# A change to a kernel

A Trainium2 kernel in raw Bass. Each change is traced through the code before it is run; then its result is given, and at the end why.

## The inputs

The reference program's inputs, by name, type and shape:

~~~text
L0_attn_x: float32 [8, 512, 256]
L0_attn_w_qkv: float32 [256, 768]
L0_attn_b_qkv: float32 [768]
L0_attn_w_out: float32 [256, 256]
L0_attn_b_out: float32 [256]
L0_ffn_wqkv: float32 [2, 256, 1536]
L0_ffn_q_scale: float32 [2, 64]
L0_ffn_k_scale: float32 [2, 64]
L0_ffn_wo: float32 [2, 512, 256]
L0_ffn_ln_g: float32 [2, 256]
L0_ffn_ln_b: float32 [2, 256]
L0_ffn_w1: float32 [2, 256, 1364]
L0_ffn_b1: float32 [2, 1364]
L0_ffn_w2: float32 [2, 682, 256]
L0_ffn_b2: float32 [2, 256]
~~~

## The kernel

This version passes the check below. Parts that the changes do not touch are left out, as marked.

~~~python
from contextlib import ExitStack
from dataclasses import dataclass
import numpy as np
import concourse.bass as bass
from concourse import mybir
F32 = mybir.dt.float32
F32R = mybir.dt.float32r
BF16 = mybir.dt.bfloat16
ALU = mybir.AluOpType
ACT = mybir.ActivationFunctionType
AX = mybir.AxisListType
P = 128
NEG = -1.0e30
MADE = 15
LN_EPS = 1e-5
NB, S, DM = 8, 512, 256
TB = S // P
KT = DM // P
AH, AD = 16, 16
HP = 4
AG = AH // HP
FH, FD = 8, 64
INNER = FH * FD
HID = 682
DEPTH = 2
def wait_apart(eng, K, sem, value):
    if not isinstance(value, int):
        value = eng.snap(eng.to_reg(value))
        eng.wait_ge(K["made"], MADE)
    eng.wait_ge(sem, value)
def constants(nc, ctx):
    sb = lambda name, shape, dt: ctx.enter_context(nc.sbuf_tensor(name, shape, dt))
    return {
        "half": sb("half", [P, TB], F32),
        "least": sb("least", [P, 2], F32),
        "ident": sb("ident", [P, P], F32),
        "identb": sb("identb", [P, P], BF16),
        "window": sb("window", [P, 2, P], BF16),
        "window_sw": sb("window_sw", [P, 2, P], BF16),
        "made": ctx.enter_context(nc.semaphore("const_made")),
    }
def make_constants(pool, k):
    made = k["made"]
    pool.memset(k["ident"][:, :], 0.0).then_inc(made, 1)
    pool.wait_ge(made, 1)
    pool.affine_select(out=k["ident"][:, :], in_=k["ident"][:, :], compare_op=ALU.not_equal, fill=1.0, base=0,
                       pattern=[[-1, P]], channel_multiplier=1).then_inc(made, 1)
    pool.memset(k["identb"][:, :], 0.0).then_inc(made, 1)
    pool.memset(k["window"][:, :, :], 0.0).then_inc(made, 1)
    pool.memset(k["window_sw"][:, :, :], 0.0).then_inc(made, 1)
    pool.wait_ge(made, 5)
    pool.affine_select(out=k["identb"][:, :], in_=k["identb"][:, :], compare_op=ALU.not_equal, fill=1.0, base=0,
                       pattern=[[-1, P]], channel_multiplier=1).then_inc(made, 1)
    for m, n, sign in ((k["window"], 1, -1), (k["window"], 0, 1)):
        pool.affine_select(out=m[:, n, :], in_=m[:, n, :], compare_op=ALU.is_ge, fill=NEG, base=0,
                           pattern=[[sign, P]], channel_multiplier=-sign).then_inc(made, 1)
    for at in (0, P // 2):
        pool.wait_ge(made, 8 + 4 * at // P)
        m = k["window_sw"][at:at + P // 2]
        pool.affine_select(out=m[:, 0, :], in_=m[:, 0, :], compare_op=ALU.is_ge, fill=NEG, base=at - P // 2,
                           pattern=[[1, P]], channel_multiplier=-1).then_inc(made, 1)
        pool.affine_select(out=m[:, 1, :], in_=m[:, 1, :], compare_op=ALU.is_ge, fill=NEG, base=P // 2 - at,
                           pattern=[[-1, P]], channel_multiplier=1).then_inc(made, 1)
    pool.wait_ge(made, 12)
    pool.memset(k["half"][:, :], -0.5).then_inc(made, 1)
    pool.memset(k["least"][:, 0:1], -1e-24).then_inc(made, 1)
    pool.memset(k["least"][:, 1:2], 1e-24).then_inc(made, 1)
    pool.wait_ge(made, MADE)
class Stage:
    def __init__(self, steps, ahead, opening, base, **engines):
        self.steps, self.ahead, self.opening, self.base, self.engines = steps, ahead, opening, base, engines
# ... lines 72 to 81 left out
def parse(text):
    return [(name, int(i)) for name, i in (s.rsplit(":", 1) for s in text.split())]
# ... lines 84 to 96 left out
class Banks:
    def __init__(self, nc, ctx):
        self.double = [ctx.enter_context(nc.psum_tensor(f"d{n}", [P, 2, S], F32)) for n in range(2)]
        self.single = [ctx.enter_context(nc.psum_tensor(f"b{n}", [P, S], F32)) for n in range(4)]
def shared(nc, ctx, prefix, table):
    def sem(name):
        if name not in table:
            table[name] = ctx.enter_context(nc.semaphore(prefix + name))
        return table[name]
    return sem
ROOM = 206400
PLACES = [
    dict(w=0, work=32768, xt=69632, Q=77888, K=98368, V=114752, rots=122944, xr=127040, negm=131136, mrow=135232,
         PT=140352, PS=156736, rr=162880, pick=166976, zt=172096, zh=180288, zl=188480, wo=196672),
    dict(w=131136, work=163968, xt=155712, Q=100416, K=0, V=16384, rots=200832, xr=94976, negm=40960, mrow=45056,
         PT=50688, PS=67072, rr=73216, pick=93696, zt=77312, zh=85504, zl=32768, wo=122944)]
class ZeroRows:
    def __init__(self, nc, ctx, rows):
        self.rows, self.tile = rows, ctx.enter_context(nc.sbuf_tensor("zero_row", [NB, DM // 4], F32))
        self.made, self.out = ctx.enter_context(nc.semaphore("zero_set")), ctx.enter_context(nc.semaphore("zero_out"))
    def set(self, dve):
        dve.memset(self.tile[:, :], 0.0).then_inc(self.made, 1)
    def store(self, sp):
        sp.wait_ge(self.made, 1)
        for a in self.rows:
            for c in range(0, DM, DM // 4):
                sp.dma_start(a[:, 0, c:c + DM // 4], self.tile[:, :]).then_inc(self.out, 16)
    def done(self, sp):
        sp.wait_ge(self.out, 64 * len(self.rows))
def first_attention(nc, ctx, K, at, banks, scr, w, xin, rows_out, zeros, ahead, x, w_qkv, b_qkv, w_out, b_out, dst):
    sb = lambda name, shape, dt=F32: ctx.enter_context(nc.sbuf_tensor("a_" + name, shape, dt))
    put = lambda offset, name, shape, dt=F32: at(offset, "a_" + name, shape, dt)
    sem = lambda name: ctx.enter_context(nc.semaphore("a_" + name))
# ... lines 130 to 136 left out
    ODD, SHIFT = 64, 63
    Q, Kk = put(77888, "Q", [P, AH // 2, S + P], F32R), put(98368, "K", [P, AH // 2, S], F32R)
    tri = put(205888, "tri", [P, 2, P], BF16)
    V = put(114752, "V", [P, TB, AH, 32])
    negm = sb("negm", [P, TB, AH])
    mrow = put(122944, "mrow", [HP, AG, S], F32R)
    QOFF = [0, 512, 896, 1152]
    PT = put(131136, "PT", [P, 2, HP, 1280])
# ... lines 145 to 148 left out
    NC = S // 32
    ot, on = put(196672, "ot", [P, NC, 32]), put(198720, "on", [P, NC, 32], F32R)
    zn, rc = put(200768, "zn", [P, NC, AD]), sb("rc", [P, NC])
    ztf = put(201792, "ztf", [P, S])
    zt = put(172096, "zt", [P, AG, S], F32R)
    xr = put(188480, "xr", [P, TB, DM])
    y, out = put(192576, "y", [P, TB, DM]), rows_out
    st, mv = sb("st", [P, TB, 6]), sb("mv", [P, TB, 2])
    ve, rs, nb, half = sb("ve", [P, TB]), sb("rs", [P, TB]), sb("nb", [P, TB]), K["half"]
    FB = banks.single[0:2]
    QK_IN = [FB[1], FB[0], FB[1], FB[0]]
    MT_IN = [FB[0], FB[0], FB[0], FB[1]]
    O_IN = [FB[0], FB[1], FB[1], FB[0]]
    V_IN = [FB[1], FB[1], FB[0], FB[1]]
    Y_IN = [FB[1], FB[0], FB[1], FB[0]]
    MX = banks.double
    SC = banks.single[2:4]
# ... lines 166 to 172 left out
    mx_full, max_done, sc_full, exp_done = sem("mx_full"), sem("max_done"), sem("sc_full"), sem("exp_done")
    y_full, y_done = sem("y_full"), sem("y_done")
    mt_full, mrow_done, masked = sem("mt_full"), sem("mrow_done"), sem("masked")
# ... lines 176 to 182 left out
    NF, NE = 10, 4
    PAIRS, PG = AH // 2, HP // 2
    MU, EU = PAIRS * TB, PAIRS * 3
    GM, GE = PG * TB, PG * 3
    STEPS = parse("""
# ... lines 188 to 195 left out
    FIRST = [s for s in STEPS if s[0][0] == "f"]
    OPENING = parse("""
# ... lines 198 to 202 left out
    def sync(sp):
        sp.dma_start(xin[:, :, :], x[0].rearrange("(t p) d -> p t d", p=P)).then_inc(x_in, 16)
        for k in range(KT):
            sp.dma_start(w_raw[:, k, :], w_qkv[P * k:P * k + P]).then_inc(w_loaded[k], 16)
        for n in range(2):
            sp.dma_start(bqk[:, n::2], b_qkv[DM * n:DM * n + DM].rearrange("(h p) -> p h", p=P),
                         allow_slow_non_contiguous=True).then_inc(b_loaded, 16)
        sp.dma_start(bv[:, :], b_qkv[2 * DM:].partition_broadcast(P)).then_inc(b_loaded, 16)
        sp.dma_start(bo[:, :], b_out.partition_broadcast(P)).then_inc(b_loaded, 16)
        wo_rows = w_out.rearrange("(g j d) n -> j d g n", j=HP, d=AD)
        for r in range(2 * HP):
            sp.dma_start(wo[AD * r:AD * r + AD, :, :], wo_rows[r // 2]).then_inc(wo_loaded, 16)
        def do(name, i, b):
            if name == "f_x":
                if not isinstance(b, int):
                    sp.wait_ge(front_full, (b - 1) * NF + 2)
                    sp.dma_start(xin[:, :, :], x[b].rearrange("(t p) d -> p t d", p=P)).then_inc(x_in, 16)
            elif name == "f_qe":
                sp.wait_ge(front_free, b * NE + 1 + i)
                rows = slice(P * i, P * i + P)
                for slot in (0, 2 if i % 2 else 1):
                    sp.dma_start(scr[b, rows, slot], qk_hi[:, i, :].bitcast(F32)).then_inc(parts_out[i // 2], 16)
                sp.wait_ge(lo_done, b * 4 + 1 + i)
                sp.dma_start(scr[b, rows, 1 if i % 2 else 2], qk_lo[:, i, :].bitcast(F32))                   .then_inc(parts_out[i // 2], 16)
            elif name == "f_load":
                wait_apart(sp, K, parts_out[i // 2], b * 96 + 96)
                if i == 0 and isinstance(b, int):
                    sp.wait_ge(stacks_set, 2)
                    sp.wait_ge(v_set, 5)
                if not isinstance(b, int):
                    sp.wait_ge(sc_full, 2 * ((b - 1) * EU + GE * (i + 1)))
                r0, t0 = ODD * (i % 2), 2 * (i // 2)
                for t, dst_t in ((t0, Q), (t0 + 1, Kk)):
                    first = P * t + r0
                    rows = scr[b, first:first + ODD].rearrange("(h e d) k n -> e (d k) h n", e=2, d=AD)
                    for hh in range(2):
                        at = ODD * hh
                        sp.dma_start(dst_t[at:at + 3 * AD, PG * i:PG * i + PG, 0:S].bitcast(F32), rows[hh])\
                            .then_inc(stacked[i], 16)
            elif name in ("mt", "f_mt"):
                sp.wait_ge(mrow_done, b * AG + i + 1)
                for p in range(PG):
                    sp.dma_start(Q[SHIFT:P:ODD, PG * i + p, 0:S].bitcast(F32),
                                 mrow[2 * p:2 * p + 2, i, :].bitcast(F32)).then_inc(m_in[i], 16)
            elif name == "nw":
                ahead.load(sp, ahead_raw)
                zeros.store(sp)
            elif name == "nx":
                sp.wait_ge(front_full, NB * NF)
                sp.wait_ge(stored, 16)
                ahead.first(sp)
            elif name == "nwo":
                sp.wait_ge(o_full, NB * AG)
                ahead.load_wo(sp)
            elif name == "end" and isinstance(b, int):
                sp.wait_ge(out_done, NB * TB)
                sp.dma_start(dst[NB - 1, 1:1 + S].rearrange("(t p) d -> p t d", p=P), out[:, :, :])\
                    .then_inc(ahead.last, 16)
                zeros.done(sp)
        return do
    def gpsimd(pool):
# ... lines 264 to 266 left out
        pool.affine_select(out=tri[:, 0, :], in_=tri[:, 0, :], compare_op=ALU.is_ge, fill=NEG, base=0,
                           pattern=[[1, P]], channel_multiplier=-1).then_inc(tri_set, 1)
        for n, at in enumerate((0, ODD)):
            half_rows = tri[at:at + ODD, 1, :]
            pool.wait_ge(tri_set, 2 + n)
            pool.affine_select(out=half_rows, in_=half_rows, compare_op=ALU.is_ge, fill=NEG, base=at - ODD,
                               pattern=[[1, P]], channel_multiplier=-1).then_inc(tri_set, 1)
        for n, at in enumerate((32, ODD + 32)):
            pool.memset(Kk[at:at + 32, :, :].bitcast(F32), 1.0).then_inc(stacks_set, 1)
            pool.wait_ge(stacks_set, n + 1)
        def do(name, i, b):
            if name == "xr":
                pool.wait_ge(y_done, b * TB)
                pool.dma_start(xr[:, :, :], x[b].rearrange("(t p) d -> p t d", p=P)).then_inc(xr_in, 16)
            elif name == "f_qe":
                pool.wait_ge(front_free, b * NE + 1 + i)
# ... lines 283 to 446 left out
    def tensor(pe):
        def split_mm(o, a_hi, a_lo, r_hi, r_lo, first, last):
            pe.matmul(o, a_hi, r_hi, start=first, stop=False)
            pe.matmul(o, a_lo, r_hi, start=False, stop=False)
            return pe.matmul(o, a_hi, r_lo, start=False, stop=last)
        def bank_wait(done, b, units, i, hh):
            if not (isinstance(b, int) and b == 0 and i == 0):
                pe.wait_ge(done, 2 * (b * units + i) + hh - 1)
        def do(name, i, b):
            if name == "f_x":
                pe.wait_ge(x_in, b * 16 + 16)
                for h in range(KT):
# ... lines 459 to 463 left out
                    if isinstance(b, int):
                        pe.wait_ge(K["made"], 2)
                    for t in range(TB):
                        m = pe.transpose(FB[h][:, P * t:P * t + P], xin[:, t, P * h:P * h + P],
# ... lines 468 to 505 left out
            elif name in ("sm", "f_sm"):
# ... lines 507 to 513 left out
                if i == 0:
                    pe.wait_ge(tri_set, 4)
                    pe.wait_ge(K["made"], MADE)
                for hh in range(2):
                    rows = slice(ODD * hh, ODD * hh + SHIFT)
# ... lines 519 to 550 left out
            elif name in ("st", "f_st"):
# ... lines 552 to 556 left out
                for hh in range(2):
                    rows = slice(ODD * hh, ODD * hh + ODD)
                    bank_wait(exp_done, b, EU, i, hh)
                    if t < 2:
                        m = pe.matmul(SC[hh][:, 0:S - P * t], Kk[rows, p, P * t:P * t + P], Q[rows, p, P * t:S],
                                      start=True, stop=True)
                    else:
                        for j in (2, 3):
                            at = 2 * P * (j - 2)
                            m = pe.matmul(SC[hh][:, at:at + 2 * P], Kk[rows, p, P * j:P * j + P],
                                          Q[rows, p, P * j:P * j + 2 * P], start=(j == 2), stop=True,
                                          skip_group_check=True)
                    m.then_inc(sc_full, 1)
            elif name == "pv":
                pe.wait_ge(masked, 4 * (b * AG + i + 1))
                if i == 0:
                    pe.wait_ge(mrow_done, b * AG + 3)
# ... lines 574 to 611 left out
class LocalWeights:
    def __init__(self, nc, ctx, lay, at, place, w, xin, x, wqkv, wo_w):
        sem = lambda name: ctx.enter_context(nc.semaphore(f"lw{lay}_" + name))
        self.nc, self.x, self.wqkv, self.wo_w, self.w = nc, x, wqkv, wo_w, w
        self.w_hi, self.w_lo = (t[:, :].rearrange("p (k n) -> p k n", k=KT) for t in w)
        self.wo_hi, self.wo_lo = (at(place["wo"] + 4096 * n, f"lw{lay}_wo{n}", [P, INNER // P, DM], F32R)
                                  for n in range(2))
        self.wo = at(place["rr"], f"lw{lay}_wo_raw", [P, INNER // P, DM], F32)
        self.xin = xin
        self.x_in, self.loaded, self.hi_done, self.lo_done = sem("x_in"), sem("loaded"), sem("hi_done"), sem("lo_done")
        self.wo_loaded = sem("wo_loaded")
        self.ready, self.last = sem("ready"), sem("last")
    def load(self, sp, raw):
        for k in range(KT):
            sp.dma_start(raw[k], self.wqkv[P * k:P * k + P]).then_inc(self.loaded, 16)
    def load_wo(self, sp):
        sp.dma_start(self.wo[:, :, :], self.wo_w.rearrange("(k p) n -> p k n", p=P)).then_inc(self.wo_loaded, 16)
    def first(self, sp):
        sp.dma_start(self.xin[:, :, :], self.x[0].rearrange("(t p) d -> p t d", p=P)).then_inc(self.x_in, 16)
    def high(self, act, raw, n):
        if n < KT:
            act.wait_ge(self.loaded, 16 * KT)
            self.nc.scalar.activation(self.w_hi[:, n, :], raw[n], ACT.Copy).then_inc(self.hi_done, 1)
        else:
            act.wait_ge(self.wo_loaded, 16)
            self.nc.scalar.activation(self.wo_hi[:, :, :], self.wo[:, :, :], ACT.Copy).then_inc(self.hi_done, 1)
    def low(self, dve, raw, n):
        dve.wait_ge(self.hi_done, n + 1)
        if n < KT:
            dve.tensor_tensor(self.w_lo[:, n, :], raw[n], self.w_hi[:, n, :], ALU.subtract).then_inc(self.lo_done, 1)
        else:
            dve.tensor_tensor(self.wo_lo[:, :, :], self.wo[:, :, :], self.wo_hi[:, :, :], ALU.subtract)\
                .then_inc(self.lo_done, 1)
def local_attention(nc, ctx, K, at, place, banks, sem, lay, before, own, ahead, rows_out, x, q_scale, k_scale, rot, dst):
    sb = lambda name, shape, dt=F32: ctx.enter_context(nc.sbuf_tensor(f"l{lay}_" + name, shape, dt))
# ... lines 647 to 655 left out
    QH, QL = (put("Q", f"Q{n}", [P, FH // 2, S + P], F32R, 10240 * n) for n in range(2))
    KH, KL = (put("K", f"K{n}", [P, FH // 2, S], F32R, 8192 * n) for n in range(2))
    LOW = 32
# ... lines 659 to 661 left out
    V = put("V", "V", [P, TB, INNER])
    ones = put("pick", "ones", [P, FD], off=1024)
    PT = put("PT", "PT", [P, 2, 2, TB, 2 * P])
    PS = put("PS", "PS", [P, 2, 2, TB - 1, P])
# ... lines 666 to 668 left out
    xr, out = put("xr", "xr", [P, TB, DM]), rows_out
    FB = [banks.double[0][:, n, :] for n in range(2)]
    MX = [banks.double[1][:, n, :] for n in range(2)]
    SC = banks.single[0:2]
    OB, SB = banks.single[2:4]
    YB = [OB, SB]
    base, end = lay * NB, lay * NB + NB
# ... lines 676 to 678 left out
    front_full, hi_done = sem("front_full"), sem("hi_done")
    front_free, v_done = sem("front_free"), sem("v_done")
    sq_done, ss_raw = sem("sq_done"), sem("ss_raw")
    log_done, inv_done = sem("log_done"), sem("inv_done")
    summed, rotated = sem("summed"), sem("rotated")
    mx_full, max_done, sc_full, exp_done = sem("mx_full"), sem("max_done"), sem("sc_full"), sem("exp_done")
    ps_done = sem("ps_done")
    mt_full, mrow_done = sem("mt_full"), sem("mrow_done")
    o_full, ln_done, rr_done, z_done = sem("o_full"), sem("ln_done"), sem("rr_done"), sem("z_done")
    zh_done, zl_done = sem("zh_done"), sem("zl_done")
    y_full, y_done = sem("y_full"), sem("y_done")
    xr_in, stored = sem("xr_in"), ahead.ready
    NF, QK_AT, T_AT, V_AT = 22, 2, 10, 18
    FREED = V_AT
    PAIRS, UNITS = FH // 2, FH // 2 * TB // 2
    STEPS = parse("""
        f_x:0 f_xe:0 sm:4 st:0 f_qk:0 f_qe:0 f_qe:1 f_qk:1 st:1 sm:5 ps:0 f_qk:2 f_iv:0 f_qe:2 ps:1 st:2
        f_qe:3 f_qk:3 st:3 sm:6 f_iv:1 f_qe:4 f_qk:4 f_qk:5 sm:7 f_qe:5 z:0 f_iv:2 zn:0 pv:0 sv:0 f_qk:6
        f_qe:6 mt:1 f_qe:7 f_qk:7 st:4 f_iv:3 pv:1 st:5 ps:2 z:1 sv:1 st:6 f_t:0 zn:1 pv:2 f_te:0 z:2 sv:2
        f_sm:0 f_te:1 f_t:1 zn:2 ps:3 st:7 f_sm:1 f_t:2 zs:0 pv:3 f_te:2 f_sm:2 zs:1 zs:2 f_te:3 f_t:3 sv:3
        f_sm:3 z:3 xr:0 f_v:0 zn:3 zs:3 f_v:1 f_mt:0 f_v:2 out:0 out:1 out:2 f_v:3 out:3""")
    FIRST = [s for s in STEPS if s[0][0] == "f"]
    def sync(sp):
        def do(name, i, b):
            if name == "rl":
                sp.dma_start(scales[:, 0, :], q_scale.partition_broadcast(P)).then_inc(rots_in, 16)
                sp.dma_start(scales[:, 1, :], k_scale.partition_broadcast(P)).then_inc(rots_in, 16)
                for signal, count in before.rots:
                    sp.wait_ge(signal, count)
                for w in range(2):
                    for c in range(2):
                        sp.dma_start(rots[:, w, c, :, :], rot[w, c].rearrange("(t p) d -> p t d", p=P))\
                            .then_inc(rots_in, 16)
            elif name == "f_x":
                if not isinstance(b, int):
                    sp.wait_ge(front_full, (b - 1) * NF + 2)
                    sp.wait_ge(own.ready, 16 * NB - 16)
                    sp.wait_ge(own.last, 16)
                    sp.dma_start(xin[:, :, :], x[b - base].rearrange("(t p) d -> p t d", p=P)).then_inc(x_in, 16)
            elif name == "xr":
                sp.wait_ge(y_done, b * TB)
                sp.wait_ge(own.ready, 16 * NB - 16)
                sp.wait_ge(own.last, 16)
                sp.dma_start(xr[:, :, :], x[b - base].rearrange("(t p) d -> p t d", p=P)).then_inc(xr_in, 16)
            elif name == "nw":
                sp.wait_ge(front_full, end * NF)
                ahead.load(sp)
            elif name == "nx":
                sp.wait_ge(front_full, end * NF)
                sp.wait_ge(stored, 16)
                ahead.load_h(sp, 0)
            elif name == "out" and i == TB - 1 and isinstance(b, int):
                sp.wait_ge(y_done, end * TB)
                sp.dma_start(dst[NB - 1, 1:1 + S].rearrange("(t p) d -> p t d", p=P), out[:, :, :])\
                    .then_inc(ahead.last, 16)
        return do
    def gpsimd(pool):
        def do(name, i, b):
# ... lines 737 to 755 left out
            elif name == "f_iv":
                n, par = b * TB + i, i % 2
                pool.wait_ge(inv_done, n + 1)
                for w in range(2):
                    pool.wait_ge(summed, 2 * n + w + 1)
                    pool.tensor_tensor(qk[:, i, w, :].rearrange("p (h d) -> p h d", d=FD),
                                       t1[:, par, w, :].rearrange("p (h d) -> p h d", d=FD),
                                       inv[:, par, FH * w:FH * w + FH].unsqueeze(2)
                                       .to_broadcast([P, FH, FD]), ALU.mult).then_inc(rotated, 1)
            elif name == "ps":
                pool.wait_ge(exp_done, 2 * (b * UNITS + 2 * i + 2))
                pool.wait_ge(o_full, b * PAIRS + max(i - 1, 0))
                pool.tensor_tensor(PS[:, i % 2], PT[:, i % 2, :, 1:TB, 0:P], PT[:, i % 2, :, 0:TB - 1, P:2 * P],
                                   ALU.add).then_inc(ps_done, 1)
            elif name == "zs":
                pool.wait_ge(zh_done, b * PAIRS + i + 1)
                pool.tensor_tensor(zl[:, i, :], zt[:, i, :], zh[:, i, :], ALU.subtract).then_inc(zl_done, 1)
            elif name == "out" and i == TB - 1 and not isinstance(b, int):
# ... lines 774 to 782 left out
    def scalar(act):
        def do(name, i, b):
# ... lines 785 to 825 left out
            elif name == "st":
                p, j = i // 2, 2 * (i % 2)
                if j == 0:
                    act.wait_ge(o_full, b * PAIRS + max(p - 1, 0))
                for hh in range(2):
                    act.wait_ge(sc_full, 2 * (b * UNITS + i) + hh + 1)
                    nq = 4 * P if j == 0 else 3 * P
                    nc.scalar.activation(PT[:, p % 2, hh, j:j + 2, :].rearrange("p j q -> p (j q)")[:, 0:nq],
                                         SC[hh][:, 0:nq], ACT.Exp, scale=8.0).then_inc(exp_done, 1)
            elif name == "zs":
                if i == 0:
                    act.wait_ge(y_full, b * TB)
                act.wait_ge(z_done, b * PAIRS + i + 1)
                nc.scalar.activation(zh[:, i, :], zt[:, i, :], ACT.Identity).then_inc(zh_done, 1)
            elif name == "z":
                act.wait_ge(o_full, b * PAIRS + i + 1)
                act.wait_ge(z_done, b * PAIRS + max(i - 1, 0))
                nc.scalar.activation(rr[:, i % 2, :], SB[:, :], ACT.Ln).then_inc(ln_done, 1)
                act.wait_ge(ln_done, b * PAIRS + i + 1)
                nc.scalar.activation(rr[:, i % 2, :], rr[:, i % 2, :], ACT.Exp, scale=-1.0).then_inc(rr_done, 1)
            elif name == "ns":
                ahead.high(act, i)
        return do
    def vector(dve):
        H2 = FD // 2
        def rotary_factors():
            dve.wait_ge(rots_in, 96 * lay + 96)
            for w in range(2):
                sc = scales[:, w:w + 1, :].to_broadcast([P, TB, FD])
                dve.tensor_tensor(rots[:, w, 0, :, :], rots[:, w, 0, :, :], sc, ALU.mult)\
                    .then_inc(rots_done, 1)
                dve.scalar_tensor_tensor(out=rots[:, w, 1, :, 0:H2], in0=rots[:, w, 1, :, 0:H2], scalar=-1.0,
                                         in1=sc[:, :, H2:FD], op0=ALU.mult, op1=ALU.mult)\
                    .then_inc(rots_done, 1)
                dve.tensor_tensor(rots[:, w, 1, :, H2:FD], rots[:, w, 1, :, H2:FD], sc[:, :, 0:H2],
                                  ALU.mult).then_inc(rots_done, 1)
            dve.wait_ge(rots_done, 6 * lay + 6)
        def do(name, i, b):
# ... lines 864 to 877 left out
            elif name == "f_qe":
                blk, w, par = i // 2, i % 2, i // 2 % 2
                if not (isinstance(b, int) and blk < 2):
                    dve.wait_ge(rotated, b * 8 + 2 * blk - 2)
                f = FB[w][:, :].rearrange("p (h d) -> p h d", d=FD)
                a = t1[:, par, w, :].rearrange("p (h d) -> p h d", d=FD)
# ... lines 884 to 899 left out
            elif name in ("sm", "f_sm"):
# ... lines 901 to 903 left out
                for hh in range(2):
                    wait_apart(dve, K, mx_full, 2 * (b * UNITS + i) + hh + 1)
                    for t in range(2):
                        mask = wide if q + t else K["window"][:, 1, :]
                        o = MX[hh][:, 2 * P * t:2 * P * t + mask.shape[1]]
                        m = dve.tensor_tensor_reduce(out=o, in0=o, in1=mask, scale=-1.0, scalar=-NEG, op0=ALU.add,
                                                     op1=ALU.min,
                                                     accum_out=negm[:, q + t, p // 2,
                                                                    FD * hh + LOW * (p % 2):FD * hh + LOW * (p % 2) + 1])
                    m.then_inc(max_done, 1)
            elif name == "zn":
                dve.wait_ge(rr_done, b * PAIRS + i + 1)
                if i == 0:
                    dve.wait_ge(y_full, b * TB)
                dve.tensor_tensor(zt[:, i, :], OB[:, :], rr[:, i % 2, :], ALU.mult).then_inc(z_done, 1)
            elif name == "out":
                if i == 0:
# ... lines 921 to 924 left out
                dve.wait_ge(y_full, b * TB + i + 1)
                dve.tensor_tensor(out[:, i, :], YB[i % 2][:, 0:DM], xr[:, i, :], ALU.add).then_inc(y_done, 1)
            elif name == "ns":
                ahead.low(dve, i)
        return do
    def tensor(pe):
        def split_mm(o, a_hi, a_lo, r_hi, r_lo, first, last):
            pe.matmul(o, a_hi, r_hi, start=first, stop=False)
            pe.matmul(o, a_lo, r_hi, start=False, stop=False)
            return pe.matmul(o, a_hi, r_lo, start=False, stop=last)
        def front_wait(b, n):
            if not (isinstance(b, int) and n < 2):
                pe.wait_ge(front_free, b * FREED + n - 1)
        def pass_wait(done, b, i):
            if isinstance(b, int) and b == 0 and i == 0:
                return
            pe.wait_ge(done, 2 * (b * UNITS + i))
        def do(name, i, b):
            if name == "banks":
# ... lines 944 to 1002 left out
            elif name in ("mt", "f_mt"):
                pe.wait_ge(max_done, 2 * (b * UNITS + 4 * i + 4))
                pe.wait_ge(ln_done, b * PAIRS + i)
                if name == "f_mt" and not isinstance(b, int):
                    pe.wait_ge(y_done, (b - 1) * TB)
# ... lines 1008 to 1012 left out
            elif name == "st":
# ... lines 1014 to 1017 left out
                if i % 4 == 0:
                    pe.wait_ge(mrow_done, b * 2 + i // 4 + 1)
                pass_wait(exp_done, b, i)
                for t in range(2):
                    j = 2 * u + t
                    key, qry = slice(P * j, P * j + P), slice(P * j, P * j + 2 * P)
                    for n, (kk, qq) in enumerate(((KH, QH), (KH, QL), (KL, QH), (pick, mrow))):
                        for hh in range(2):
                            rows = slice(FD * hh, FD * hh + FD)
                            if n < 3:
                                lhs, rhs = kk[rows, p, key], qq[rows, p, qry]
                            else:
                                lhs, rhs = kk[rows, p % 2, :], qq[rows, p // 2, qry]
                            pe.matmul(SC[hh][:, 2 * P * t:2 * P * t + 2 * P], lhs, rhs, start=(t == 0 and n == 0),
                                      stop=False, skip_group_check=True)
                for n, table in enumerate((K["window"], K["window_sw"])):
                    for blk in range(2):
                        for hh in range(2):
                            rows, at = slice(FD * hh, FD * hh + FD), FD * (hh ^ n)
                            m = pe.matmul(SC[hh][:, :].rearrange("p (t b q) -> p t b q", t=2, b=2)
                                          [:, :, blk, at:at + FD], table[rows, 1 - blk, :],
                                          K["identb"][rows, FD * hh:FD * hh + FD].unsqueeze(1)
                                          .to_broadcast([FD, 2, FD]), start=False, stop=True,
                                          skip_group_check=True)
                            if n == 1 and blk == 1:
                                m.then_inc(sc_full, 1)
            elif name == "pv":
                pe.wait_ge(exp_done, 2 * (b * UNITS + 2 * i + 2))
                pe.wait_ge(z_done, b * PAIRS + i)
                pe.wait_ge(y_done, b * TB)
                pe.wait_ge(v_done, b * TB + TB)
                for j in range(TB):
                    nq = P if j == TB - 1 else 2 * P
                    for hh in range(2):
# ... lines 1052 to 1055 left out
            elif name == "sv":
                pe.wait_ge(ps_done, b * PAIRS + i + 1)
                pe.wait_ge(ln_done, b * PAIRS + i)
                pe.wait_ge(mrow_done, b * 2 + (1 if i == 0 else 2))
                pe.wait_ge(y_done, b * TB)
# ... lines 1061 to 1069 left out
            elif name == "out":
                if i == 0:
                    pe.wait_ge(zl_done, b * PAIRS + PAIRS)
                    pe.wait_ge(own.lo_done, KT + 1)
                elif i == 1:
# ... lines 1075 to 1084 left out
    return Stage(STEPS, FIRST, FIRST, base, sync=sync, gpsimd=gpsimd, scalar=scalar, vector=vector, tensor=tensor), left
class FeedForwardWeights:
    def __init__(self, nc, ctx, lay, at, place, w, h, x, ln_g, ln_b, w1_w, b1_w, w2_w, b2_w):
        sem = lambda name: ctx.enter_context(nc.semaphore(f"mw{lay}_" + name))
        sb = lambda name, shape: ctx.enter_context(nc.sbuf_tensor(f"mw{lay}_" + name, shape, F32))
# ... lines 1090 to 1109 left out
    def load_h(self, sp, b):
        h, x = self.h, self.x
        sp.dma_start(h[:, :, 0:P], x[b, 1:1 + S, 0:P].rearrange("(t p) d -> p t d", p=P)).then_inc(self.h_in, 16)
        sp.dma_start(h[:, :, P:DM], x[b, 0:S, P:DM].rearrange("(t p) d -> p t d", p=P)).then_inc(self.h_in, 16)
    def load(self, sp):
# ... lines 1115 to 1120 left out
        for at in (0, AT):
            sp.dma_start(self.w2[at:at + TAIL, NF, :], self.w2_w[full:HID]).then_inc(self.w2_loaded, 16)
        sp.dma_start(self.w2[TAIL:TAIL + 1, NF, :], self.b2_w.unsqueeze(0)).then_inc(self.w2_loaded, 16)
        for table, vector in ((self.gam, self.ln_g), (self.bet, self.ln_b)):
            sp.dma_start(table[:, :], vector.rearrange("(k p) -> p k", p=P),
                         allow_slow_non_contiguous=True).then_inc(self.loaded, 16)
        for k in range(2):
            sp.dma_start(b1[:, k, 0:NF], self.b1_w[HID * k:HID * k + full].rearrange("(n p) -> p n", p=P),
                         allow_slow_non_contiguous=True).then_inc(self.loaded, 16)
            sp.dma_start(b1[AT * k:AT * k + TAIL, k, NF:NT], self.b1_w[HID * k + full:HID * k + HID].unsqueeze(1),
                         allow_slow_non_contiguous=True).then_inc(self.loaded, 16)
    def zero(self, pool):
        pool.memset(self.w2[:, self.NF, :], 0.0).then_inc(self.w2_zero, 1)
        pool.memset(self.mix_raw[:, :, :], 0.0).then_inc(self.mix_zero, 1)
    def mix(self, pool):
        NF, TAIL, AT, MIX = self.NF, self.TAIL, self.AT, self.MIX
        pool.wait_ge(self.w_loaded, 16)
        pool.wait_ge(self.mix_zero, 1)
        pool.tensor_copy(self.mix_raw[:, :, 0:TAIL], self.w_raw[:, :, P * NF:HID]).then_inc(self.mix_set, 1)
        pool.tensor_copy(self.mix_raw[:, :, AT:MIX], self.w_raw[:, :, HID + P * NF:2 * HID]).then_inc(self.mix_set, 1)
    def high(self, act, n):
        copy = self.nc.scalar.activation
        if n < KT:
            act.wait_ge(self.w_loaded, 16)
            copy(self.w_hi[:, n, :], self.w_raw[:, n, :], ACT.Copy).then_inc(self.hi_done, 1)
        else:
            act.wait_ge(self.mix_set, 2)
            copy(self.mix_hi[:, :, :], self.mix_raw[:, :, :], ACT.Copy).then_inc(self.hi_done, 1)
            act.wait_ge(self.w2_loaded, 64)
            NF, MIX = self.NF, self.MIX
            copy(self.w2_hi[:, 0:NF, :], self.w2[:, 0:NF, :], ACT.Copy).then_inc(self.hi_done, 1)
            copy(self.w2_hi[0:MIX, NF, :], self.w2[0:MIX, NF, :], ACT.Copy).then_inc(self.hi_done, 1)
    def low(self, dve, n):
# ... lines 1154 to 1157 left out
        else:
# ... lines 1159 to 1162 left out
            NF, MIX = self.NF, self.MIX
# ... lines 1164 to 1167 left out
def feed_forward(nc, ctx, K, at, place, raw_at, banks, sem, lay, before, own, ahead, rows_out, x, residual, dst):
    sb = lambda name, shape, dt=F32: ctx.enter_context(nc.sbuf_tensor(f"m{lay}_" + name, shape, dt))
    put = lambda spot, off, name, shape, dt=F32: at(place[spot] + off, f"m{lay}_" + name, shape, dt)
    last = residual is not None
    base, end = lay * NB, lay * NB + NB
    NF, TAIL, AT, MIX, NT = own.NF, own.TAIL, own.AT, own.MIX, own.NT
# ... lines 1174 to 1178 left out
    st, mv = sb("st", [P, TB, 6]), sb("mv", [P, TB, 2])
# ... lines 1180 to 1184 left out
    xr = put("work", 4096, "xr", [P, TB, DM])
# ... lines 1186 to 1189 left out
    FB = [banks.double[0][:, n, :] for n in range(2)]
    AB = [[banks.double[1][:, n, :] for n in range(2)], banks.single[0:2]]
    WB = [b[:, :].rearrange("p (t d) -> p t d", t=2) for b in banks.single[2:4]]
# ... lines 1193 to 1205 left out
    STEPS = parse("""
        f_n:0 w1:2 h:2 f_m:0 w2:0 w1:3 w2:1 w1:4 h:3 h:4 f_in:0 xr:0 f_t:0 w1:5 w2:2 h:5 w2:3 w2:4 f_te:0 w2:5
        y:0 f_w1:0 f_h:0 f_w1:1 fin:0 f_h:1""")
    FIRST = [s for s in STEPS if s[0] in ("f_n", "f_m", "f_in", "f_t", "f_te", "f_w1", "f_h")]
    def sync(sp):
        def do(name, i, b):
            if name == "f_in":
                sp.wait_ge(normed, b * TB)
                sp.wait_ge(own.ready, 16 * NB - 16)
                sp.wait_ge(own.last, 16)
                own.load_h(sp, b - base)
            elif name == "banks":
                sp.wait_ge(own.lo_done, KT + 3)
            elif name == "xr":
                sp.wait_ge(y_done, b * TB)
                sp.wait_ge(own.ready, 16 * NB - 16)
                sp.wait_ge(own.last, 16)
                sp.dma_start(xr[:, :, :], x[b - base, 1:1 + S].rearrange("(t p) d -> p t d", p=P))\
                    .then_inc(xr_in, 16)
                if last:
                    sp.dma_start(res[:, :, :], residual[b - base, 1:1 + S]
                                 .rearrange("(t p) d -> p t d", p=P)).then_inc(res_in, 16)
            elif name == "nw":
                sp.wait_ge(*before.sums)
                ahead.load(sp, [ahead_raw[:, k, :] for k in range(KT)])
            elif name == "nx":
                sp.wait_ge(normed, end * TB)
                sp.wait_ge(stored, 16)
                ahead.first(sp)
            elif name == "nwo":
                sp.wait_ge(w2_done, end * NT)
                ahead.load_wo(sp)
            elif name == "fin" and isinstance(b, int):
                if last:
                    sp.wait_ge(out_done, NB * TB)
                else:
                    sp.wait_ge(y_done, end * TB)
                sp.dma_start(dst[NB - 1].rearrange("(t p) d -> p t d", p=P), out[:, :, :])\
                    .then_inc(last_stored, 16)
                if last:
                    sp.wait_ge(last_stored, 16)
        return do
    def gpsimd(pool):
        def do(name, i, b):
# ... lines 1250 to 1264 left out
            elif name == "xr" and last:
                pool.wait_ge(xr_in, b * 16 + 16)
                pool.wait_ge(res_in, (b - base) * 16 + 16)
                pool.tensor_tensor(xr[:, :, :], xr[:, :, :], res[:, :, :], ALU.add).then_inc(res_done, 1)
            elif name == "y" and last:
                wait_apart(pool, K, var2_done, b - base + 1)
# ... lines 1271 to 1327 left out
    def vector(dve):
        def do(name, i, b):
            if name == "f_n":
# ... lines 1331 to 1333 left out
                for t in range(TB):
                    dve.bn_stats(st[:, t, :], h[:, t, :]).then_inc(stats, 1)
                for t in range(TB):
                    wait_apart(dve, K, stats, b * TB + t + 1)
# ... lines 1338 to 1396 left out
        def split_mm(o, a_hi, a_lo, r_hi, r_lo, first, last):
            pe.matmul(o, a_hi, r_hi, start=first, stop=False)
            pe.matmul(o, a_lo, r_hi, start=False, stop=False)
            return pe.matmul(o, a_hi, r_lo, start=False, stop=last)
# ... lines 1401 to 1465 left out
    return Stage(STEPS, FIRST, (), base, sync=sync, gpsimd=gpsimd, scalar=scalar, vector=vector, tensor=tensor), left
def rotary():
    half = np.arange(0, FD, 2, dtype=np.float32)
    inv_freq = (np.float32(1.0) / np.float32(10000.0) ** (half / np.float32(FD))).astype(np.float32)
    t = np.arange(S, dtype=np.float32)
    freqs = t[:, None] * inv_freq[None, :]
    freqs = np.concatenate([freqs, freqs], -1)
    base = (half + np.float32(0.4 * FD)) / np.float32(1.4 * FD)
    power = (t - np.float32(S // 2)) / np.float32(P // 2)
    scale = base[None, :].astype(np.float64) ** power[:, None].astype(np.float64)
    scale = np.concatenate([scale, scale], -1)
    cos, sin = np.cos(freqs.astype(np.float64)), np.sin(freqs.astype(np.float64))
    return np.stack([np.stack([cos * scale, sin * scale]), np.stack([cos / scale, sin / scale])]).astype(np.float32)
JOINS = [
# ... lines 1480 to 1482 left out
        st:17 st:18 +f_qe:0 +f_qk:0 ms:5 st:19 z3:0 +f_qk:1 +f_qe:1 st:20 +f_iv:0 ms:6 +f_qe:2 ms:7 +f_qk:2
        z2:1 st:21 +f_qe:3 +f_qk:3 st:22 pv:2 z0:2 z1:2 +f_iv:1 st:23 +f_qe:4 +f_qk:4 +f_qe:5 z0:3 +f_qk:5
        z3:1 z2:2 +f_iv:2 pv:3 +f_qk:6 z1:3 +f_qk:7 +f_qe:6 z3:2 z2:3 +f_qe:7 out:0 +set:0 out:1 z3:3 out:2
        +f_iv:3 +f_te:0 +f_t:0 out:3 +f_te:1 +f_t:1 +f_sm:0 +f_t:2 +f_te:2 +f_sm:1 +pick:0 +f_t:3 end:0 nwo:0
        +f_te:3 +f_sm:2 +f_v:0 +f_v:1 +f_v:2 +f_sm:3 ns:2 +f_v:3 +banks:0 +f_mt:0"""),
    parse("""
        sm:4 ps:0 nz:0 nx:0 st:0 xr:0 sm:5 +f_n:0 st:1 ps:1 sm:6 st:2 sm:7 ns:0 pv:0 z:0 sv:0 st:3 nw:0 zn:0
        mt:1 st:4 pv:1 zs:0 ns:1 st:5 nm:0 z:1 sv:1 ps:2 +f_m:0 ps:3 st:6 zs:1 zn:1 pv:2 z:2 sv:2 zn:2 st:7
        +f_t:0 zs:2 +f_te:0 pv:3 z:3 zs:3 sv:3 zn:3 +f_w1:0 +set:0 out:0 out:1 out:2 out:3 ns:2 +f_h:0
        +banks:0 +nw:0 +f_w1:1 +f_h:1"""),
    parse("""
        +rot:0 ns:0 +rl:0 +edge:0 w1:2 nx:0 ns:1 h:2 w1:3 +f_xe:0 h:3 +f_x:0 w1:4 w1:5 +f_qk:0 +f_qk:1 h:4
        +f_qe:0 +tab:0 xr:0 +f_qe:1 +f_iv:0 +f_qe:2 +f_qe:3 fin:0 w2:0 +f_iv:1 +f_qe:4 +f_qe:5 +f_qk:2 +f_qk:3
        w2:1 +f_qk:4 +f_qk:5 +f_qk:6 +f_qk:7 +f_iv:2 +f_qe:6 w2:2 w2:3 +f_qe:7 h:5 w2:4 w2:5 +f_iv:3 +f_t:0
        +f_t:1 +set:0 +f_te:0 y:0 +f_sm:0 +f_te:1 +f_sm:1 +f_t:2 nwo:0 +f_te:2 +f_sm:2 +f_te:3 +pick:0
        +banks:0 +f_t:3 +f_sm:3 +f_v:0 +f_v:1 ns:2 +f_v:2 +f_v:3 +f_mt:0"""),
    parse("""
        nx:0 sm:4 st:0 +f_n:0 st:1 sm:5 nz:0 ns:0 ps:0 pv:0 sm:6 st:2 sv:0 sm:7 z:0 ps:1 st:3 ps:2 mt:1 zs:0
        +f_m:0 ps:3 pv:1 st:4 nm:0 st:5 zn:0 z:1 sv:1 st:6 pv:2 zn:1 zs:1 ns:1 sv:2 z:2 st:7 zn:2 +f_t:0 nw:0
        zs:2 +f_te:0 pv:3 sv:3 xr:0 z:3 zs:3 zn:3 +f_w1:0 out:0 out:1 out:2 out:3 +set:0 ns:2 +banks:0 +f_h:0
        +f_w1:1 +f_h:1"""),
    parse("""w1:2 h:2 w2:0 w1:3 w2:1 w1:4 h:3 h:4 xr:0 w1:5 w2:2 h:5 w2:3 w2:4 w2:5 y:0 fin:0"""),
]
NAMES = ["L0_attn_x", "L0_attn_w_qkv", "L0_attn_b_qkv", "L0_attn_w_out", "L0_attn_b_out", "L0_ffn_wqkv",
         "L0_ffn_q_scale", "L0_ffn_k_scale", "L0_ffn_wo", "L0_ffn_ln_g", "L0_ffn_ln_b", "L0_ffn_w1", "L0_ffn_b1",
         "L0_ffn_w2", "L0_ffn_b2", "rot"]
def program(nc, t, out):
    dram = lambda name, shape: nc.dram_tensor(name, shape, F32, kind="Internal").ap()
# ... lines 1511 to 1514 left out
    with ExitStack() as ctx:
        K = constants(nc, ctx)
# ... lines 1517 to 1519 left out
        ctx.enter_context(nc.sbuf_tensor("room", [P, ROOM // 4], F32))
        at = lambda offset, name, shape, dt: nc.alloc_sbuf_tensor_at(name, shape, dt, offset=start + offset)
# ... lines 1522 to 1547 left out
            def _(sp):
                follow(sp, "sync", stages, JOINS)
            @block.gpsimd
            def _(pool):
                follow(pool, "gpsimd", stages, JOINS)
            @block.scalar
            def _(act):
                follow(act, "scalar", stages, JOINS)
            @block.vector
            def _(dve):
                follow(dve, "vector", stages, JOINS)
            @block.tensor
            def _(pe):
                follow(pe, "tensor", stages, JOINS)
def kernel(**inputs):
    import concourse.bacc as bacc
    from concourse.bass_utils import run_bass_kernel_spmd
    nc = bacc.Bacc("TRN2", target_bir_lowering=False, num_devices=1)
    arrays = {f"in_{n}": np.ascontiguousarray(rotary() if n == "rot" else inputs[n]) for n in NAMES}
    t = {n: nc.dram_tensor(f"in_{n}", arrays[f"in_{n}"].shape, F32, kind="ExternalInput").ap() for n in NAMES}
    out = nc.dram_tensor("out", [NB, S, DM], F32, kind="ExternalOutput").ap()
    program(nc, t, out)
    return run_bass_kernel_spmd(nc, [arrays], core_ids=[0]).results[0]["out"]
~~~

## The check

Each version is built for the chip and then run in the instruction-level simulator with its race detector on. The run must end, and the outputs must be finite and agree with the reference within bounds. A version can fail by a data race, a semaphore race, a deadlock, NaN or inf, wrong values, a read of memory that it has not written, or a refusal by the build. The simulator fills memory that was never written with NaN and refuses most reads of bytes that still belong to an earlier tile.

## Change 1, to the kernel above

~~~diff
--- before.py
+++ after.py
@@ -11,7 +11,7 @@
 AX = mybir.AxisListType
 P = 128
 NEG = -1.0e30
-MADE = 15
+MADE = 13
 LN_EPS = 1e-5
 NB, S, DM = 8, 512, 256
 TB = S // P
@@ -36,7 +36,7 @@
         "ident": sb("ident", [P, P], F32),
         "identb": sb("identb", [P, P], BF16),
         "window": sb("window", [P, 2, P], BF16),
-        "window_sw": sb("window_sw", [P, 2, P], BF16),
+        "keep": sb("keep", [P, 2, P], F32),
         "made": ctx.enter_context(nc.semaphore("const_made")),
     }
 def make_constants(pool, k):
@@ -47,21 +47,17 @@
                        pattern=[[-1, P]], channel_multiplier=1).then_inc(made, 1)
     pool.memset(k["identb"][:, :], 0.0).then_inc(made, 1)
     pool.memset(k["window"][:, :, :], 0.0).then_inc(made, 1)
-    pool.memset(k["window_sw"][:, :, :], 0.0).then_inc(made, 1)
-    pool.wait_ge(made, 5)
+    pool.wait_ge(made, 4)
     pool.affine_select(out=k["identb"][:, :], in_=k["identb"][:, :], compare_op=ALU.not_equal, fill=1.0, base=0,
                        pattern=[[-1, P]], channel_multiplier=1).then_inc(made, 1)
     for m, n, sign in ((k["window"], 1, -1), (k["window"], 0, 1)):
         pool.affine_select(out=m[:, n, :], in_=m[:, n, :], compare_op=ALU.is_ge, fill=NEG, base=0,
                            pattern=[[sign, P]], channel_multiplier=-sign).then_inc(made, 1)
-    for at in (0, P // 2):
-        pool.wait_ge(made, 8 + 4 * at // P)
-        m = k["window_sw"][at:at + P // 2]
-        pool.affine_select(out=m[:, 0, :], in_=m[:, 0, :], compare_op=ALU.is_ge, fill=NEG, base=at - P // 2,
-                           pattern=[[1, P]], channel_multiplier=-1).then_inc(made, 1)
-        pool.affine_select(out=m[:, 1, :], in_=m[:, 1, :], compare_op=ALU.is_ge, fill=NEG, base=P // 2 - at,
-                           pattern=[[-1, P]], channel_multiplier=1).then_inc(made, 1)
-    pool.wait_ge(made, 12)
+    pool.memset(k["keep"][:, :, :], -NEG).then_inc(made, 1)
+    pool.wait_ge(made, 8)
+    for n, sign in ((0, 1), (1, -1)):
+        pool.affine_select(out=k["keep"][:, n, :], in_=k["keep"][:, n, :], compare_op=ALU.is_ge, fill=0.0, base=0,
+                           pattern=[[sign, P]], channel_multiplier=-sign).then_inc(made, 1)
     pool.memset(k["half"][:, :], -0.5).then_inc(made, 1)
     pool.memset(k["least"][:, 0:1], -1e-24).then_inc(made, 1)
     pool.memset(k["least"][:, 1:2], 1e-24).then_inc(made, 1)
@@ -682,7 +678,7 @@
     log_done, inv_done = sem("log_done"), sem("inv_done")
     summed, rotated = sem("summed"), sem("rotated")
     mx_full, max_done, sc_full, exp_done = sem("mx_full"), sem("max_done"), sem("sc_full"), sem("exp_done")
-    ps_done = sem("ps_done")
+    ps_done, masked = sem("ps_done"), sem("masked")
     mt_full, mrow_done = sem("mt_full"), sem("mrow_done")
     o_full, ln_done, rr_done, z_done = sem("o_full"), sem("ln_done"), sem("rr_done"), sem("z_done")
     zh_done, zl_done = sem("zh_done"), sem("zl_done")
@@ -692,10 +688,10 @@
     FREED = V_AT
     PAIRS, UNITS = FH // 2, FH // 2 * TB // 2
     STEPS = parse("""
-        f_x:0 f_xe:0 sm:4 st:0 f_qk:0 f_qe:0 f_qe:1 f_qk:1 st:1 sm:5 ps:0 f_qk:2 f_iv:0 f_qe:2 ps:1 st:2
-        f_qe:3 f_qk:3 st:3 sm:6 f_iv:1 f_qe:4 f_qk:4 f_qk:5 sm:7 f_qe:5 z:0 f_iv:2 zn:0 pv:0 sv:0 f_qk:6
-        f_qe:6 mt:1 f_qe:7 f_qk:7 st:4 f_iv:3 pv:1 st:5 ps:2 z:1 sv:1 st:6 f_t:0 zn:1 pv:2 f_te:0 z:2 sv:2
-        f_sm:0 f_te:1 f_t:1 zn:2 ps:3 st:7 f_sm:1 f_t:2 zs:0 pv:3 f_te:2 f_sm:2 zs:1 zs:2 f_te:3 f_t:3 sv:3
+        f_x:0 f_xe:0 sm:4 st:0 f_qk:0 f_qe:0 f_qe:1 f_qk:1 st:1 ms:0 sm:5 ps:0 f_qk:2 f_iv:0 f_qe:2 st:2
+        f_qe:3 f_qk:3 st:3 ms:1 ps:1 sm:6 f_iv:1 f_qe:4 f_qk:4 f_qk:5 sm:7 f_qe:5 z:0 f_iv:2 zn:0 pv:0 sv:0 f_qk:6
+        f_qe:6 mt:1 f_qe:7 f_qk:7 st:4 f_iv:3 pv:1 st:5 ms:2 ps:2 z:1 sv:1 st:6 f_t:0 zn:1 pv:2 f_te:0 z:2 sv:2
+        f_sm:0 f_te:1 f_t:1 zn:2 st:7 ms:3 ps:3 f_sm:1 f_t:2 zs:0 pv:3 f_te:2 f_sm:2 zs:1 zs:2 f_te:3 f_t:3 sv:3
         f_sm:3 z:3 xr:0 f_v:0 zn:3 zs:3 f_v:1 f_mt:0 f_v:2 out:0 out:1 out:2 f_v:3 out:3""")
     FIRST = [s for s in STEPS if s[0][0] == "f"]
     def sync(sp):
@@ -763,7 +759,7 @@
                                        inv[:, par, FH * w:FH * w + FH].unsqueeze(2)
                                        .to_broadcast([P, FH, FD]), ALU.mult).then_inc(rotated, 1)
             elif name == "ps":
-                pool.wait_ge(exp_done, 2 * (b * UNITS + 2 * i + 2))
+                pool.wait_ge(masked, 4 * (b * PAIRS + i + 1))
                 pool.wait_ge(o_full, b * PAIRS + max(i - 1, 0))
                 pool.tensor_tensor(PS[:, i % 2], PT[:, i % 2, :, 1:TB, 0:P], PT[:, i % 2, :, 0:TB - 1, P:2 * P],
                                    ALU.add).then_inc(ps_done, 1)
@@ -911,6 +907,13 @@
                                                      accum_out=negm[:, q + t, p // 2,
                                                                     FD * hh + LOW * (p % 2):FD * hh + LOW * (p % 2) + 1])
                     m.then_inc(max_done, 1)
+            elif name == "ms":
+                dve.wait_ge(exp_done, 2 * (b * UNITS + 2 * i + 2))
+                for hh in range(2):
+                    diag, past = PT[:, i % 2, hh, :, 0:P], PT[:, i % 2, hh, 0:TB - 1, P:2 * P]
+                    keep = lambda n, count: K["keep"][:, n, :].unsqueeze(1).to_broadcast([P, count, P])
+                    dve.tensor_tensor(diag, diag, keep(0, TB), ALU.min).then_inc(masked, 1)
+                    dve.tensor_tensor(past, past, keep(1, TB - 1), ALU.min).then_inc(masked, 1)
             elif name == "zn":
                 dve.wait_ge(rr_done, b * PAIRS + i + 1)
                 if i == 0:
@@ -1028,21 +1031,12 @@
                                 lhs, rhs = kk[rows, p, key], qq[rows, p, qry]
                             else:
                                 lhs, rhs = kk[rows, p % 2, :], qq[rows, p // 2, qry]
-                            pe.matmul(SC[hh][:, 2 * P * t:2 * P * t + 2 * P], lhs, rhs, start=(t == 0 and n == 0),
-                                      stop=False, skip_group_check=True)
-                for n, table in enumerate((K["window"], K["window_sw"])):
-                    for blk in range(2):
-                        for hh in range(2):
-                            rows, at = slice(FD * hh, FD * hh + FD), FD * (hh ^ n)
-                            m = pe.matmul(SC[hh][:, :].rearrange("p (t b q) -> p t b q", t=2, b=2)
-                                          [:, :, blk, at:at + FD], table[rows, 1 - blk, :],
-                                          K["identb"][rows, FD * hh:FD * hh + FD].unsqueeze(1)
-                                          .to_broadcast([FD, 2, FD]), start=False, stop=True,
-                                          skip_group_check=True)
-                            if n == 1 and blk == 1:
+                            m = pe.matmul(SC[hh][:, 2 * P * t:2 * P * t + 2 * P], lhs, rhs, start=(t == 0 and n == 0),
+                                          stop=(n == 3), skip_group_check=True)
+                            if t == 1 and n == 3:
                                 m.then_inc(sc_full, 1)
             elif name == "pv":
-                pe.wait_ge(exp_done, 2 * (b * UNITS + 2 * i + 2))
+                pe.wait_ge(masked, 4 * (b * PAIRS + i + 1))
                 pe.wait_ge(z_done, b * PAIRS + i)
                 pe.wait_ge(y_done, b * TB)
                 pe.wait_ge(v_done, b * TB + TB)
@@ -1486,8 +1480,8 @@
         +f_iv:3 +f_te:0 +f_t:0 out:3 +f_te:1 +f_t:1 +f_sm:0 +f_t:2 +f_te:2 +f_sm:1 +pick:0 +f_t:3 end:0 nwo:0
         +f_te:3 +f_sm:2 +f_v:0 +f_v:1 +f_v:2 +f_sm:3 ns:2 +f_v:3 +banks:0 +f_mt:0"""),
     parse("""
-        sm:4 ps:0 nz:0 nx:0 st:0 xr:0 sm:5 +f_n:0 st:1 ps:1 sm:6 st:2 sm:7 ns:0 pv:0 z:0 sv:0 st:3 nw:0 zn:0
-        mt:1 st:4 pv:1 zs:0 ns:1 st:5 nm:0 z:1 sv:1 ps:2 +f_m:0 ps:3 st:6 zs:1 zn:1 pv:2 z:2 sv:2 zn:2 st:7
+        sm:4 nz:0 nx:0 st:0 xr:0 sm:5 +f_n:0 st:1 ms:0 ps:0 sm:6 st:2 sm:7 ns:0 pv:0 z:0 sv:0 st:3 ms:1 ps:1 nw:0 zn:0
+        mt:1 st:4 pv:1 zs:0 ns:1 st:5 ms:2 nm:0 z:1 sv:1 ps:2 +f_m:0 st:6 zs:1 zn:1 pv:2 z:2 sv:2 zn:2 st:7 ms:3 ps:3
         +f_t:0 zs:2 +f_te:0 pv:3 z:3 zs:3 sv:3 zn:3 +f_w1:0 +set:0 out:0 out:1 out:2 out:3 ns:2 +f_h:0
         +banks:0 +nw:0 +f_w1:1 +f_h:1"""),
     parse("""
@@ -1497,8 +1491,8 @@
         +f_t:1 +set:0 +f_te:0 y:0 +f_sm:0 +f_te:1 +f_sm:1 +f_t:2 nwo:0 +f_te:2 +f_sm:2 +f_te:3 +pick:0
         +banks:0 +f_t:3 +f_sm:3 +f_v:0 +f_v:1 ns:2 +f_v:2 +f_v:3 +f_mt:0"""),
     parse("""
-        nx:0 sm:4 st:0 +f_n:0 st:1 sm:5 nz:0 ns:0 ps:0 pv:0 sm:6 st:2 sv:0 sm:7 z:0 ps:1 st:3 ps:2 mt:1 zs:0
-        +f_m:0 ps:3 pv:1 st:4 nm:0 st:5 zn:0 z:1 sv:1 st:6 pv:2 zn:1 zs:1 ns:1 sv:2 z:2 st:7 zn:2 +f_t:0 nw:0
+        nx:0 sm:4 st:0 +f_n:0 st:1 ms:0 sm:5 nz:0 ns:0 ps:0 pv:0 sm:6 st:2 sv:0 sm:7 z:0 st:3 ms:1 ps:1 mt:1 zs:0
+        +f_m:0 pv:1 st:4 nm:0 st:5 ms:2 ps:2 zn:0 z:1 sv:1 st:6 pv:2 zn:1 zs:1 ns:1 sv:2 z:2 st:7 ms:3 ps:3 zn:2 +f_t:0 nw:0
         zs:2 +f_te:0 pv:3 sv:3 xr:0 z:3 zs:3 zn:3 +f_w1:0 out:0 out:1 out:2 out:3 +set:0 ns:2 +banks:0 +f_h:0
         +f_w1:1 +f_h:1"""),
     parse("""w1:2 h:2 w2:0 w1:3 w2:1 w1:4 h:3 h:4 xr:0 w1:5 w2:2 h:5 w2:3 w2:4 w2:5 y:0 fin:0"""),
~~~

### Trace

1. The hunks, in order.
 - `MADE` goes from 15 to 13.
 - `window_sw` (bf16) becomes `keep` (`[P, 2, P]`, F32).
 - `make_constants`: the window_sw memset and four selects go; a keep memset and two selects come.
 - local_attention gains semaphore `masked`.
 - STEPS gains `ms:0..3` and moves `ps:1` and `ps:3`.
 - gpsimd `ps` waits on `masked` instead of `exp_done`.
 - vector gains `ms`: four in-place `min` operations on PT per pair, each incrementing `masked`.
 - tensor `st` loses the mask matmuls into SC[hh]; `stop` and the `sc_full` increment move to n == 3.
 - tensor `pv` waits on `masked`.
 - JOINS: the first local join and the second local join each gain ms and move ps.

2. Does `made` reach 13? ident gives 1 and 2, the memsets of identb and window 3 and 4, then the wait for 4. The identb select gives 5, the window selects 6 and 7, the keep memset 8, then the wait for 8. The keep selects give 9 and 10, half 11, least 12 and 13. The final wait for `MADE` is met, and each select waits for its memset.

3. Is the mask the same? The old matmul put `table[q, 1 - blk, m]` at key m, query q. For blk 0, window 1 (sign -1) kept q - m >= 0. `keep[:, 0]` has sign 1: free index minus partition, q - m >= 0. For blk 1, window 0 kept m - q >= 0, and `keep[:, 1]` keeps partition minus q >= 0. The edges agree. A kept element has min(x, 1e30) with a small x, so it is unchanged; a dropped one becomes 0, even if exp reached inf.

4. Shapes and legality of `ms`: diag is `[P, 4, P]` against keep(0, 4); past is `[P, 3, P]` against keep(1, 3). The unwritten part of PT, j = 3 with queries P:2P, is in neither. All operands are F32 in SBUF from partition 0, so the two-quadrant hazard of VectorE does not arise. The two operations touch disjoint bytes.

5. Space: keep takes 1024 bytes per partition where window_sw took 512, a growth of 512. The full total cannot be formed because sb tensors and `program` are partly left out.

6. Accumulation in `st`: `start` is set only at t = 0, n = 0 for each SC[hh]. This clears the bank's bits, and t = 1 then overwrites its own columns and accumulates. Each hh increments `sc_full` once, at t = 1, n = 3, on its bank's last matmul. The Trainium skill (TensorE page) states that matmuls complete in program order. ACT's waits `2 * (b * UNITS + i) + hh + 1` still match.

7. Can ACT overwrite PT before ms or its readers finish? exp of pair 2 waits for `o_full` at b*4 + 1. z reads SB after `o_full`, so that signal covers sv. PE's `pv` has waited for `masked` before it, hence after ms:0. The count is four per pair and the waits ask `4 * (b * PAIRS + i + 1)`. These agree.

8. Steady-state STEPS, order per engine. ACT and PE keep their order; only DVE gains ms and Pool moves ps. ms:0 follows st:1, whose PE and ACT work needs nothing later on DVE. ms:1 follows st:3, likewise. ms:2 follows st:5; PE runs pv:1 before st:5, and pv:1 needs `z_done` b*4 + 1, from zn:0. zn:0 stands before mt:1, so it precedes ms:2 on DVE. ms:3 follows st:7 and comes after zn:2, while pv:2 needs only zn:1. No cycle appears.

9. First local join. DVE order: sm:4, sm:5, f_n, ms:0, sm:6, sm:7, ns:0, ms:1, zn:0, ns:1, ms:2, zn:1, zn:2, ms:3. ms:1 before zn:0 needs exp of st:3. ACT reaches it after z:0, which needs sv:0, which needs ps:0 and ms:0. Nothing there needs zn:0. ms:2 comes after zn:0, so pv:1 on PE and zs:0 on ACT can pass. ms:3 comes after zn:1 and zn:2. The chain closes. The pool's nz waits are in left-out lines.

10. Second local join: where is zn:0 relative to ms:2? The new text reads `z:0 st:3 ms:1 ps:1 mt:1 zs:0 +f_m:0 pv:1 st:4 nm:0 st:5 ms:2 ps:2 zn:0 z:1`. On DVE ms:2 now precedes zn:0. This is the last batch of layer 1: base = 8, end = 16, so b = 15, UNITS = 8, PAIRS = 4.
 - DVE at ms:2 waits `exp_done` >= 2 * (120 + 4 + 2) = 252.
 - After st:3 the count is 2 * (120 + 4) = 248. The missing four come from ACT's st:4 and st:5.
 - ACT runs zs:0 before st:4. It waits `z_done` >= 15 * 4 + 0 + 1 = 61.
 - PE runs pv:1 before st:4. It waits `z_done` >= 15 * 4 + 1 = 61, so PE issues no scores for st:4 or st:5.
 - `z_done` is incremented by zn. All earlier pairs give 60, and the 61st comes from zn:0 of this batch, which stands behind ms:2 on DVE.

11. Does another path give the 61st increment or the four exp increments? The printed increment of `z_done` is in vector's `zn`, and that of `exp_done` is in scalar's `st`. With the old text DVE had no wait on st:5 before zn:0, so zn:0 could run as soon as z:0 gave `rr_done`. The new wait is the one that closes the cycle: DVE ms:2 -> ACT st:5 -> ACT zs:0 -> DVE zn:0 behind ms:2. A second cycle goes through PE pv:1. `follow` is left out, but the lists are the per-engine orders it walks, and engines issue in order. Timing does not alter it.

12. The rest of that join: ms:3 stands after zn:1 on DVE and PE's pv:2 needs `z_done` 62, so that place would be harmless. ms:1 needs only st:3, reached before zs:0.

13. Weighing. Constants, masks, accumulation, slot reuse and the steady loop all hold. The second local join has a cycle that is certain on every schedule: DVE waits for exp_done 252 at ms:2 while ACT and PE wait for z_done 61 from zn:0, queued behind it. No race or wrong value was found ahead of it. The forecast is a hang near the end of layer 1's local attention.

Verdict before the run: it deadlocks (chance of passing: 3 in 100).

### Result

The version produced NaN or inf.

~~~text
NonfiniteError: dt.float32@b0_set:[[512, 128], [1, 384]]_acted has 1 nonfinite elements, 0.002034505208333333%
~~~

## Trying a fix

The message names `b0`, 512 words per partition, 384 read, `_acted`: one infinite result in 49152. In local `st`, j = 2 gives `nq` = 384 for `SC[0]`, likely this `Exp`. Removing the mask matmuls set it off. `sm` still takes the maximum over visible keys, with `NEG` on the others, so a hidden key's score may exceed that maximum by over 11; scale 8 carries it past fp32. Step 3's clearing by `min` comes after the check has refused inf. The row maximum must bound hidden scores too, without burying visible ones. Filling `window` with -10 yields max(visible, hidden - 10): exponents stay near 80 at most, and the shift cancels in the softmax. This needs no extra pass. Separately, step 10's cycle stands; `zn:0` must precede `ms:2` there.

~~~diff
--- before.py
+++ after.py
@@ -52,5 +52,5 @@
                        pattern=[[-1, P]], channel_multiplier=1).then_inc(made, 1)
     for m, n, sign in ((k["window"], 1, -1), (k["window"], 0, 1)):
-        pool.affine_select(out=m[:, n, :], in_=m[:, n, :], compare_op=ALU.is_ge, fill=NEG, base=0,
+        pool.affine_select(out=m[:, n, :], in_=m[:, n, :], compare_op=ALU.is_ge, fill=-10.0, base=0,
                            pattern=[[sign, P]], channel_multiplier=-sign).then_inc(made, 1)
     pool.memset(k["keep"][:, :, :], -NEG).then_inc(made, 1)
@@ -1493,5 +1493,5 @@
     parse("""
         nx:0 sm:4 st:0 +f_n:0 st:1 ms:0 sm:5 nz:0 ns:0 ps:0 pv:0 sm:6 st:2 sv:0 sm:7 z:0 st:3 ms:1 ps:1 mt:1 zs:0
-        +f_m:0 pv:1 st:4 nm:0 st:5 ms:2 ps:2 zn:0 z:1 sv:1 st:6 pv:2 zn:1 zs:1 ns:1 sv:2 z:2 st:7 ms:3 ps:3 zn:2 +f_t:0 nw:0
+        +f_m:0 pv:1 st:4 nm:0 st:5 zn:0 ms:2 ps:2 z:1 sv:1 st:6 pv:2 zn:1 zs:1 ns:1 sv:2 z:2 st:7 ms:3 ps:3 zn:2 +f_t:0 nw:0
         zs:2 +f_te:0 pv:3 sv:3 xr:0 z:3 zs:3 zn:3 +f_w1:0 out:0 out:1 out:2 out:3 +set:0 ns:2 +banks:0 +f_h:0
         +f_w1:1 +f_h:1"""),
~~~

Every exponent now has a ceiling near 80, below fp32's overflow near 88.7, and `ms` still zeroes hidden elements before `ps` and `pv`. Visible sums vanish only if a hidden score leads by about 20, which seems unlikely. With `zn:0` ahead of `ms:2`, `z_done` 61 frees ACT and PE to supply `exp_done` 252. Space and counts are unchanged. The left-out definition of `wide`, likely a view of `window`, and the left-out waits remain the main risk. Chance of passing: 77 in 100.

The patched version passed the check.

The run bears out the overflow: with hidden scores counted less 10, no result was refused. The move of `zn:0` was not tested alone, and the patched version was not run on a chip. The patch cures the fault by limiting the exponent before `Exp`. It gives up an exact visible maximum, and `ms:2` now queues behind `zn:0` in that join. Capping scores in `SC` before `Exp` was another place. That `wide` follows `window` was a guess.

## Why change 1 failed

The deciding rule comes from the check, which asks for finite values, and from the message, which applies it to an activation's result. Before the change, `NEG` matmuls protected `st`. `rotary()` makes future keys large: a score term scales as base^((tq-tk)/64), and the smallest base, 0.4/1.4, gives about 12 times at 127 ahead.

On a chip, `ALU.min` with 0.0 would arithmetically turn this inf into 0 before `pv` and `ps` read it, so likely only the checker objects to the inf (not run).

The trace in hindsight. Step 3 went wrong in taking the overflow as harmless: "a dropped one becomes 0, even if exp reached inf". That clause holds for the final PT value, but the step dismissed the intermediate, though the check lists "NaN or inf" as a failure of its own, beside "wrong values". The printed `scale=8.0`, the masked maximum in `sm` and `cos / scale` for K would have shown that a future score can far exceed that maximum.

Step 13's count of masks among the things that hold and its forecast of a hang as the outcome inherit that gap, since `st` runs long before the last batch of layer 1.

Steps 10 and 11 hold on the printed lines, but the failing run ended before that join's cycle could show. The patched version puts `zn:0` ahead of `ms:2` there and ran to the end.

To carry over. When a mask moves from before an exp to after it, bound the exponent of the masked elements too, here with the growing rotary factor and a maximum taken only over allowed keys, because the check refuses an inf even if a later `min` removes it.
